# A change to a kernel

A Trainium2 kernel in Tile. Each change is traced through the code before it is run; then its result is given, and at the end why.

## The inputs

From the reference program:

~~~python
kernel_name = 'mk_recurrent_d2_jaxref_r8_ea5fa5'
~~~

The reference program's inputs, by name, type and shape:

~~~text
L0_attn_x: float32 [2, 512, 512]
L0_ffn_gate_w: float32 [512, 8]
L0_ffn_up_w: float32 [512, 1024]
L0_ffn_down_w: float32 [1024, 512]
L0_ffn_fc1_w: float32 [512, 256]
L0_ffn_fc2_w: float32 [256, 512]
L0_ffn_expert_w: float32 [256, 256]
L0_ffn_ln_gamma: float32 [512]
L0_ffn_ln_beta: float32 [512]
L1_attn_norm_w: float32 [512]
L1_attn_in_proj_w: float32 [18560, 512]
L1_attn_conv_w: float32 [10240, 4]
L1_attn_conv_b: float32 [10240]
L1_attn_dt_bias: float32 [128]
L1_attn_A_log: float32 [128]
L1_attn_Dp: float32 [128]
L1_attn_gnorm_w: float32 [8192]
L1_attn_out_proj_w: float32 [512, 8192]
L1_ffn_gate_q: int32 [1792, 512]
L1_ffn_gate_s: float32 [1792, 4]
L1_ffn_up_q: int32 [1792, 512]
L1_ffn_up_s: float32 [1792, 4]
L1_ffn_down_q: int32 [512, 1792]
L1_ffn_down_s: float32 [512, 14]
~~~

## The kernel

This version passes the check below. Parts that the changes do not touch are left out, as marked.

~~~python
from contextlib import ExitStack
import concourse.bass as bass
import concourse.tile as tile
from concourse import mybir
from concourse.masks import make_identity, make_lower_triangular, make_upper_triangular
from concourse._compat import with_exitstack
F32 = mybir.dt.float32
I32 = mybir.dt.int32
AF = mybir.ActivationFunctionType
ALU = mybir.AluOpType
PSUM = bass.MemoryType.PSUM
DRAM = bass.MemoryType.DRAM
P = 128
D = 512
B = 2
S = 512
T = B * S
KD = D // P
NT = T // P
EPS = 1e-5
INT0 = 1024
LAT = 256
TOPK = 6
NH = 128
HP = 64
NG = 8
NST = 128
DIN = NH * HP
KCONV = 4
NCH = S // P
GH = NH // NG
HH = GH // 2
GW = GH * HP
GT = GW // P
I1 = 1792
@with_exitstack
def fused_kernel(
    ctx: ExitStack,
    tc: tile.TileContext,
    x,
# ... lines 41 to 67 left out
):
    nc = tc.nc
    const = ctx.enter_context(tc.tile_pool(name="const", bufs=1, side="left"))
    dram = ctx.enter_context(tc.tile_pool(name="scratch", bufs=1, space=DRAM))
    ident = const.tile([P, P], F32, tag="ident", name="ident")
    make_identity(nc, ident)
    upper = const.tile([P, P], F32, tag="upper", name="upper")
    make_upper_triangular(nc, upper, val=1.0, diag=True)
    after = const.tile([P, P], F32, tag="after", name="after")
    make_lower_triangular(nc, after, val=1.0, diag=False)
    ones = const.tile([P, P], F32, tag="ones", name="ones")
    nc.gpsimd.memset(ones, 1.0)
    acc = [const.tile([P, D], F32, tag=f"acc{rt}", name=f"acc{rt}") for rt in range(NT)]
    x1_d = dram.tile([T, D], F32, tag="x1_d", name="x1_d")
    g1_d = dram.tile([T, D], F32, tag="g1_d", name="g1_d")
    def rows(rt):
        return bass.ts(rt, P)
    def rsqrt(dst, src, scale):
        nc.vector.tensor_scalar(dst, src, scale, EPS, ALU.mult, ALU.add)
        nc.scalar.activation(dst, dst, AF.Sqrt)
        nc.vector.reciprocal(dst, dst)
    def moments(pool, src, mv, name):
        st = pool.tile([P, 6], F32, tag="bnst", name=f"bnst_{name}", bufs=2)
        nc.vector.bn_stats(st, src)
        nc.vector.bn_aggr(mv, st)
    early = ExitStack()
    wring = early.enter_context(tc.tile_pool(name="wring", bufs=6, side="right"))
    def ring(name, dtype=F32):
        return wring.tile([P, 4, 512], dtype, tag="w", name=name)
    x1p = early.enter_context(tc.tile_pool(name="x1", bufs=1, side="right"))
    x1 = [x1p.tile([P, D], F32, tag=f"x{rt}", name=f"x1_{rt}") for rt in range(NT)]
    for rt in range(NT):
        nc.sync.dma_start(x1[rt], x[rows(rt), :])
    with ExitStack() as l0:
        keep = l0.enter_context(tc.tile_pool(name="l0", bufs=1, side="left"))
        psum = l0.enter_context(tc.tile_pool(name="l0ps", bufs=1, space=PSUM))
        def bank(name, shape=(P, 512)):
            return psum.tile(list(shape), F32, tag="mm", name=name, bufs=6)
        f_sb = keep.tile([P, KD, 512], F32, tag="f", name="f_sb")
# ... lines 107 to 114 left out
        fc1_sb = keep.tile([P, KD, LAT], F32, tag="fc1", name="fc1_sb")
        nc.sync.dma_start(fc1_sb, fc1_w.rearrange("(k p) l -> p k l", p=P))
        ex_sb = keep.tile([P, 2, LAT], F32, tag="ex", name="ex_sb")
        nc.sync.dma_start(ex_sb, expert_w.rearrange("(k p) l -> p k l", p=P))
        fc2_sb = keep.tile([P, 2, D], F32, tag="fc2", name="fc2_sb")
        nc.sync.dma_start(fc2_sb, fc2_w.rearrange("(k p) l -> p k l", p=P))
        gw_sb = keep.tile([P, KD, 8], F32, tag="gw", name="gw_sb")
# ... lines 122 to 129 left out
        gam = keep.tile([P, D], F32, tag="gam", name="gam")
        nc.sync.dma_start(gam, ln_gamma.partition_broadcast(P))
        bet = keep.tile([P, D], F32, tag="bet", name="bet")
        nc.sync.dma_start(bet, ln_beta.partition_broadcast(P))
        xnT = keep.tile([P, KD, T], F32, tag="xnT", name="xnT")
        mv0 = keep.tile([P, NT, 2], F32, tag="mv0", name="mv0")
        rs0 = keep.tile([P, NT], F32, tag="rs0", name="rs0")
        for rt in range(NT):
            moments(keep, x1[rt], mv0[:, rt, :], f"a{rt}")
        rsqrt(rs0, mv0[:, :, 1], 1.0)
        for rt in range(NT):
            xn = keep.tile([P, D], F32, tag="xn", name=f"xn{rt}", bufs=2)
# ... lines 142 to 144 left out
            pt = psum.tile([P, KD, P], F32, tag="tr", name=f"xnt{rt}", bufs=2)
# ... lines 146 to 148 left out
        for b in range(B):
            cols = bass.ts(b, S)
            xf, sq = [], []
            for c in range(4):
# ... lines 153 to 161 left out
                xft = keep.tile([P, S], F32, tag=f"xf{c}", name=f"xf{b}_{c}")
                nc.vector.tensor_copy(xft, ps)
                sqt = keep.tile([P, S], F32, tag=f"sq{c}", name=f"sq{b}_{c}")
# ... lines 165 to 168 left out
            for r in range(NCH):
# ... lines 170 to 174 left out
                co = keep.tile([P, D + 2], F32, tag="co", name=f"co{b}_{r}", bufs=2)
                nc.gpsimd.memset(co[:, D : D + 2], -3.0e38)
                nc.vector.tensor_copy(co[:, :D], ps)
                m8 = keep.tile([P, 8], F32, tag="m8", name=f"m8{b}_{r}", bufs=2)
                nc.vector.max(m8, co[:, :D])
                nm = keep.tile([P, 1], F32, tag="nm", name=f"nm{b}_{r}", bufs=2)
                nc.vector.tensor_scalar(nm, m8[:, 0:1], -1.0, None, ALU.mult)
                e8 = keep.tile([P, 8], F32, tag="e8", name=f"e8{b}_{r}", bufs=2)
                zs = keep.tile([P, 1], F32, tag="zs", name=f"zs{b}_{r}", bufs=2)
# ... lines 184 to 186 left out
                mk = keep.tile([P, D + 2], F32, tag="mk", name=f"mk{b}_{r}", bufs=2)
# ... lines 188 to 192 left out
                w = keep.tile([P, D], F32, tag=f"w{r}", name=f"w{b}_{r}")
# ... lines 194 to 197 left out
            for o in range(INT0 // P):
# ... lines 199 to 207 left out
                h = keep.tile([P, S], F32, tag=f"h{o}", name=f"h{b}_{o}")
# ... lines 209 to 211 left out
            xl = keep.tile([P, 2, S], F32, tag="xl", name=f"xl{b}")
# ... lines 213 to 223 left out
            eo = keep.tile([P, 2, S], F32, tag="eo", name=f"eo{b}")
# ... lines 225 to 232 left out
            mvf = keep.tile([P, NCH, 2], F32, tag="mvf", name=f"mvf{b}")
            rsf = keep.tile([P, NCH], F32, tag="rsf", name=f"rsf{b}")
            for r in range(NCH):
# ... lines 236 to 241 left out
                l8 = keep.tile([P, 8], F32, tag="l8", name=f"l8{rt}", bufs=2)
                nc.vector.max(l8, pl)
                rw = keep.tile([P, 1], F32, tag="rw", name=f"rw{rt}", bufs=2)
# ... lines 245 to 250 left out
                f = keep.tile([P, D], F32, tag=f"ff{r}", name=f"ff{rt}")
# ... lines 252 to 273 left out
            wT = keep.tile([P, KD, S], F32, tag="wT", name=f"wT{b}")
            for r in range(NCH):
                pt = psum.tile([P, KD, P], F32, tag="tr", name=f"wt{b}{r}", bufs=2)
# ... lines 277 to 280 left out
            for lo in range(2):
# ... lines 282 to 294 left out
                a_re = keep.tile([P, S], F32, tag=f"sq{re}", name=f"are{b}_{lo}")
                a_im = keep.tile([P, S], F32, tag=f"sq{im}", name=f"aim{b}_{lo}")
                t_re = keep.tile([P, S], F32, tag="tre", name=f"tre{b}_{lo}", bufs=1)
                t_im = keep.tile([P, S], F32, tag="tim", name=f"tim{b}_{lo}", bufs=1)
# ... lines 299 to 308 left out
            for r in range(NCH):
# ... lines 310 to 315 left out
                nc.vector.tensor_tensor(fl[r], fl[r], ps, ALU.mult)
                nc.gpsimd.tensor_tensor(x1[rt], x1[rt], fl[r], ALU.add)
                nc.gpsimd.dma_start(x1_d[rows(rt), :], x1[rt])
    wa = ctx.enter_context(tc.tile_pool(name="wa", bufs=1, side="left"))
    def load_hid(g):
        ts = []
        for h in range(2):
            t = wa.tile([P, KD, 512], F32, tag="wh", name=f"wh{g}_{h}", bufs=3)
            o0 = DIN + g * GW + h * 512
            nc.sync.dma_start(t, in_wT[:, o0 : o0 + 512].rearrange("(k p) o -> p k o", p=P))
            ts.append(t)
        return ts
    def load_bc(g):
        t = wa.tile([P, KD, 2, NST], F32, tag="wbc", name=f"wbc{g}", bufs=2)
        for j in range(2):
            o0 = 2 * DIN + (j * NG + g) * NST
            nc.sync.dma_start(
                t[:, :, j, :], in_wT[:, o0 : o0 + NST].rearrange("(k p) o -> p k o", p=P)
            )
        return t
    with ExitStack() as l1:
        keep = l1.enter_context(tc.tile_pool(name="ffn", bufs=1, side="left"))
        psum = l1.enter_context(tc.tile_pool(name="ffnps", bufs=1, space=PSUM))
        xnT = keep.tile([P, KD, T], F32, tag="xnT", name="xn1T")
        mv1 = keep.tile([P, NT, 2], F32, tag="mv1", name="mv1")
        rs1 = keep.tile([P, NT], F32, tag="rs1", name="rs1")
        for rt in range(NT):
            moments(keep, x1[rt], mv1[:, rt, :], f"b{rt}")
        rsqrt(rs1, mv1[:, :, 1], 1.0)
        for rt in range(NT):
# ... lines 346 to 348 left out
            pt = psum.tile([P, KD, P], F32, tag="tr", name=f"xn1t{rt}", bufs=2)
            for k in range(KD):
                nc.tensor.transpose(pt[:, k, :], acc[rt][:, bass.ts(k, P)], ident)
            nc.scalar.copy(xnT[:, :, rows(rt)], pt)
        def dequant(q_ap, s_ap, n0, n1, name):
            q = ring(f"q_{name}", I32)
            w = ring(f"w_{name}")
            nc.sync.dma_start(q[:, :n0, :n1], q_ap)
            nc.sync.dma_start(w[:, :n0, :n1], s_ap.partition_broadcast(P))
            nc.vector.tensor_tensor(w[:, :n0, :n1], q[:, :n0, :n1], w[:, :n0, :n1], ALU.mult)
            return w
        gl = [keep.tile([P, D], F32, tag=f"g{rt}", name=f"g1_{rt}") for rt in range(NT)]
        i0 = 0
        while i0 < I1:
# ... lines 363 to 378 left out
            it_sb = keep.tile([P, 4, T], F32, tag="it", name=f"it{i0}")
            for i in range(ni):
                for b in range(B):
                    pg = psum.tile([P, S], F32, tag="mm", name=f"pg{i0}{i}{b}", bufs=6)
# ... lines 383 to 390 left out
                    pu = psum.tile([P, S], F32, tag="mm", name=f"pu{i0}{i}{b}", bufs=6)
# ... lines 392 to 402 left out
            for rt in range(NT):
                po = psum.tile([P, D], F32, tag="mm", name=f"pf{i0}{rt}", bufs=6)
# ... lines 405 to 413 left out
        for rt in range(NT):
# ... lines 415 to 419 left out
    mix = ctx.enter_context(tc.tile_pool(name="mix", bufs=1, side="right"))
    hT = mix.tile([P, KD, T], F32, tag="hT", name="hT")
    dt = mix.tile([P, NT, NH], F32, tag="dt", name="dt")
    Af = mix.tile([P, NT, NH], F32, tag="Af", name="Af")
    ea = mix.tile([P, NT, 3, NH], F32, tag="ea", name="ea")
    ddt = ea[:, :, 1, :]
    Dp_b = mix.tile([P, NH], F32, tag="Dp", name="Dp_b")
    nc.sync.dma_start(Dp_b, Dp.partition_broadcast(P))
    cw = mix.tile([P, (DIN + 2 * NG * NST) // P, KCONV], F32, tag="cw", name="cw")
    nc.sync.dma_start(cw, conv_w)
    cb = mix.tile([P, (DIN + 2 * NG * NST) // P], F32, tag="cb", name="cb")
    nc.sync.dma_start(cb, conv_b)
    gn = mix.tile([P, DIN // P], F32, tag="gn", name="gn")
    nc.sync.dma_start(gn, gnorm_w)
    with ExitStack() as pre:
        tmp = pre.enter_context(tc.tile_pool(name="pre", bufs=1, side="left"))
        psum = pre.enter_context(tc.tile_pool(name="preps", bufs=1, space=PSUM))
        nw = tmp.tile([P, KD], F32, tag="nw", name="nw")
        nc.sync.dma_start(nw, norm_w)
        wdt = tmp.tile([P, KD, NH], F32, tag="wdt", name="wdt")
        o0 = 2 * DIN + 2 * NG * NST
        nc.sync.dma_start(wdt, in_wT[:, o0 : o0 + NH].rearrange("(k p) o -> p k o", p=P))
        dtb = tmp.tile([P, NH], F32, tag="dtb", name="dtb")
        nc.sync.dma_start(dtb, dt_bias.partition_broadcast(P))
        A_b = tmp.tile([P, NH], F32, tag="A", name="A_b")
        nc.sync.dma_start(A_b, A_log.partition_broadcast(P))
        nc.scalar.activation(A_b, A_b, AF.Exp)
        nc.vector.tensor_scalar(A_b, A_b, -1.0, None, ALU.mult)
        ssh = tmp.tile([P, NT], F32, tag="ssh", name="ssh")
        for rt in range(NT):
            jk = tmp.tile([P, D], F32, tag="jk", name=f"jkh{rt}", bufs=2)
            nc.scalar.activation(jk, acc[rt], AF.Square, accum_out=ssh[:, rt : rt + 1])
        rsqrt(ssh, ssh, 1.0 / D)
        for rt in range(NT):
            hn = tmp.tile([P, D], F32, tag="jk", name=f"hn{rt}", bufs=2)
            nc.vector.tensor_scalar(hn, acc[rt], ssh[:, rt : rt + 1], None, ALU.mult)
            pt = psum.tile([P, KD, P], F32, tag="tr", name=f"ht{rt}", bufs=2)
# ... lines 457 to 461 left out
        z = tmp.tile([P, NT, NH], F32, tag="z", name="z")
        for rt in range(NT):
            ps = psum.tile([P, NH], F32, tag="dt", name=f"pdt{rt}", bufs=2)
# ... lines 465 to 469 left out
        u = tmp.tile([P, NT, NH], F32, tag="u", name="u")
        v = tmp.tile([P, NT, NH], F32, tag="v", name="v")
        q2 = tmp.tile([P, NT, NH], F32, tag="q2", name="q2")
        nc.scalar.activation(u, z, AF.Abs)
        nc.scalar.activation(u, u, AF.Exp, scale=-1.0)
# ... lines 475 to 477 left out
        nc.vector.tensor_tensor(q2, u, u, ALU.mult)
        nc.vector.tensor_scalar(v, q2, 1.0 / 17, None, ALU.mult)
        for n in range(15, 1, -2):
            nc.vector.scalar_tensor_tensor(v, v, 1.0 / n, q2, ALU.add, ALU.mult)
        nc.vector.scalar_tensor_tensor(u, v, 1.0, u, ALU.add, ALU.mult)
        nc.vector.tensor_scalar(z, z, 0.0, None, ALU.max)
        nc.vector.scalar_tensor_tensor(dt, u, 2.0, z, ALU.mult, ALU.add)
        nc.vector.tensor_tensor(Af, dt, A_b.unsqueeze(1).to_broadcast([P, NT, NH]), ALU.mult)
        for rt in range(NT):
            ps = psum.tile([P, 3, NH], F32, tag="cs", name=f"cs{rt}", bufs=2)
            for j, m in enumerate((upper, after, ones)):
                nc.tensor.matmul(ps[:, j, :], m, Af[:, rt, :], start=True, stop=True)
            nc.scalar.activation(ea[:, rt, :, :], ps, AF.Exp)
        nc.vector.tensor_tensor(ddt, ddt, dt, ALU.mult)
    with ExitStack() as sm:
        wb = sm.enter_context(tc.tile_pool(name="wb", bufs=1, side="left"))
        wk = sm.enter_context(tc.tile_pool(name="wk", bufs=2, side="left"))
        psum = sm.enter_context(tc.tile_pool(name="mixps", bufs=2, space=PSUM))
        def proj_conv(dst, w_of, ct, b, name):
            ps = psum.tile([P, S], F32, tag="pj", name=f"pj{name}")
            for k in range(KD):
                nc.tensor.matmul(
                    ps, w_of(k), hT[:, k, bass.ts(b, S)], start=(k == 0), stop=(k == KD - 1)
                )
            nc.scalar.activation(
                dst, ps, AF.Identity, bias=cb[:, ct : ct + 1], scale=cw[:, ct, KCONV - 1 : KCONV]
            )
            for j in range(1, KCONV):
                nc.vector.scalar_tensor_tensor(
                    dst[:, j:],
                    ps[:, : S - j],
                    cw[:, ct, KCONV - 1 - j : KCONV - j],
                    dst[:, j:],
                    ALU.mult,
                    ALU.add,
                )
            nc.scalar.activation(dst, dst, AF.Silu)
        for g in range(NG):
            wh, wbc = wh_next, wbc_next
            wgt, wo = [], []
            for h in range(2):
                t = wb.tile([P, KD, 512], F32, tag="wg", name=f"wg{g}_{h}", bufs=2)
                o0 = g * GW + h * 512
                nc.sync.dma_start(t, in_wT[:, o0 : o0 + 512].rearrange("(k p) o -> p k o", p=P))
                wgt.append(t)
            for h in range(2):
                t = wb.tile([P, 4, D], F32, tag="wo", name=f"wo{g}_{h}", bufs=2)
                o0 = g * GW + h * 512
                nc.sync.dma_start(t, out_wT[o0 : o0 + 512, :].rearrange("(k p) o -> p k o", p=P))
                for k in range(4):
                    ct = g * GT + h * 4 + k
                    nc.vector.tensor_scalar(
                        t[:, k, :], t[:, k, :], gn[:, ct : ct + 1], None, ALU.mult
                    )
                wo.append(t)
            for b in range(B):
                BT = wk.tile([P, S], F32, tag="BT", name=f"BT{g}{b}", bufs=1)
                CT = wk.tile([P, S], F32, tag="CT", name=f"CT{g}{b}")
                proj_conv(BT, lambda k: wbc[:, k, 0, :], DIN // P + g, b, f"B{g}{b}")
                proj_conv(CT, lambda k: wbc[:, k, 1, :], DIN // P + NG + g, b, f"C{g}{b}")
                pb = psum.tile([P, NCH, P], F32, tag="tr", name=f"pb{g}{b}")
                for c in range(NCH):
                    nc.tensor.transpose(pb[:, c, :], BT[:, bass.ts(c, P)], ident)
                Bs = wk.tile([P, NCH, NST], F32, tag="Bs", name=f"Bs{g}{b}")
                nc.scalar.copy(Bs, pb)
                pc = psum.tile([P, NCH, P], F32, tag="tr", name=f"pc{g}{b}")
                for c in range(NCH):
                    nc.tensor.matmul(
                        pc[:, c, :], BT[:, bass.ts(c, P)], CT[:, bass.ts(c, P)], start=True, stop=True
                    )
                CB = wk.tile([P, NCH, P], F32, tag="CB", name=f"CB{g}{b}")
                nc.vector.tensor_tensor(
                    CB, pc, upper.unsqueeze(1).to_broadcast([P, NCH, P]), ALU.mult
                )
                hid = []
                for t in range(GT):
                    hd = wk.tile([P, S], F32, tag="hid", name=f"hid{g}{b}{t}", bufs=9)
                    proj_conv(
                        hd,
                        lambda k, t=t: wh[t // 4][:, k, bass.ts(t % 4, P)],
                        g * GT + t,
                        b,
                        f"h{g}{b}{t}",
                    )
                    hid.append(hd)
                if b == B - 1 and g + 1 < NG:
                    wh_next = load_hid(g + 1)
                    wbc_next = load_bc(g + 1)
                st = [None, None]
                for c in range(NCH):
                    rt = b * NCH + c
                    ssq = wk.tile([P, 2], F32, tag="ssq", name=f"ssq{g}{rt}")
                    ygT = []
                    for h in range(2):
                        nm = f"{g}_{rt}_{h}"
                        h0 = g * GH + h * HH
                        hs = bass.ds(h0, HH)
                        def per_head(a):
                            return a.unsqueeze(2).to_broadcast([P, HH, HP])
                        def heads(a):
                            return a.rearrange("p (h d) -> p h d", h=HH)
                        px = psum.tile([P, 4, P], F32, tag="tr", name=f"px{nm}")
                        for t in range(4):
                            nc.tensor.transpose(px[:, t, :], hid[h * 4 + t][:, bass.ts(c, P)], ident)
                        pxh = heads(px.rearrange("p t q -> p (t q)"))
                        hc = wk.tile([P, 512], F32, tag="hc", name=f"hc{nm}")
                        nc.vector.tensor_tensor(heads(hc), pxh, per_head(dt[:, rt, hs]), ALU.mult)
                        y = wk.tile([P, 512], F32, tag="y", name=f"y{nm}")
                        nc.vector.tensor_tensor(heads(y), pxh, per_head(Dp_b[:, hs]), ALU.mult)
                        if c < NCH - 1:
                            hcd = wk.tile([P, 512], F32, tag="hcd", name=f"hcd{nm}")
                            nc.vector.tensor_tensor(
                                heads(hcd), pxh, per_head(ddt[:, rt, hs]), ALU.mult
                            )
                        py = psum.tile([P, 512], F32, tag="yy", name=f"py{nm}")
                        for q in range(HH // 4):
                            ar = wk.tile([P, 4, P], F32, tag="ar", name=f"ar{nm}{q}")
                            nc.gpsimd.tensor_tensor(
                                ar,
                                Af[:, rt, h0 + 4 * q : h0 + 4 * q + 4]
                                .unsqueeze(2)
                                .to_broadcast([P, 4, P]),
                                upper.unsqueeze(1).to_broadcast([P, 4, P]),
                                ALU.mult,
                            )
                            pg = psum.tile([P, 4, P], F32, tag="sg", name=f"sg{nm}{q}", bufs=1)
                            nc.tensor.matmul(
                                pg.rearrange("p a i -> p (a i)"),
                                after,
                                ar.rearrange("p a i -> p (a i)"),
                                start=True,
                                stop=True,
                            )
                            lt = wk.tile([P, 4, P], F32, tag="lt", name=f"lt{nm}{q}")
                            nc.scalar.activation(lt, pg, AF.Exp)
                            nc.vector.tensor_tensor(
                                lt, lt, CB[:, c, :].unsqueeze(1).to_broadcast([P, 4, P]), ALU.mult
                            )
                            for a in range(4):
                                cs = bass.ts(4 * q + a, HP)
                                nc.tensor.matmul(
                                    py[:, cs], lt[:, a, :], hc[:, cs], start=True, stop=True
                                )
                        nc.vector.tensor_tensor(y, y, py, ALU.add)
                        if c > 0:
                            po = psum.tile([P, 512], F32, tag="yy", name=f"po{nm}")
                            nc.tensor.matmul(
                                po, CT[:, bass.ts(c, P)], st[h], start=True, stop=True
                            )
                            yo = wk.tile([P, 512], F32, tag="yo", name=f"yo{nm}", bufs=1)
                            nc.vector.tensor_tensor(
                                heads(yo), heads(po), per_head(ea[:, rt, 0, hs]), ALU.mult
                            )
                            nc.gpsimd.tensor_tensor(y, y, yo, ALU.add)
                        if c < NCH - 1:
                            pn = psum.tile([P, 512], F32, tag="yy", name=f"pn{nm}")
                            nc.tensor.matmul(pn, Bs[:, c, :], hcd, start=True, stop=True)
                            sn = wk.tile([P, 512], F32, tag=f"st{h}", name=f"st{nm}")
                            if c == 0:
                                nc.scalar.copy(sn, pn)
                            else:
                                nc.gpsimd.tensor_tensor(
                                    heads(sn), heads(st[h]), per_head(ea[:, rt, 2, hs]), ALU.mult
                                )
                                nc.vector.tensor_tensor(sn, sn, pn, ALU.add)
                            st[h] = sn
                        pg = psum.tile([P, 512], F32, tag="pj", name=f"gt{nm}")
                        for k in range(KD):
                            nc.tensor.matmul(
                                pg,
                                hT[:, k, rows(rt)],
                                wgt[h][:, k, :],
# ... lines 650 to 652 left out
                        sg = wk.tile([P, 512], F32, tag="sgt", name=f"sgt{nm}")
                        nc.scalar.activation(sg, pg, AF.Silu)
                        nc.gpsimd.tensor_tensor(y, y, sg, ALU.mult)
                        nc.scalar.activation(sg, y, AF.Square, accum_out=ssq[:, h : h + 1])
                        pt = psum.tile([P, 4, P], F32, tag="tr", name=f"yt{nm}")
                        for t in range(4):
                            nc.tensor.transpose(pt[:, t, :], y[:, bass.ts(t, P)], ident)
                        yt = wk.tile([P, 4, P], F32, tag="yt", name=f"ygT{nm}", bufs=3)
                        nc.scalar.copy(yt, pt)
                        ygT.append(yt)
                    pf = psum.tile([P, D], F32, tag="of", name=f"of{g}{rt}", bufs=1)
                    for h in range(2):
                        for t in range(4):
                            nc.tensor.matmul(
                                pf,
                                ygT[h][:, t, :],
                                wo[h][:, t, :],
                                start=(h == 0 and t == 0),
                                stop=(h == 1 and t == 3),
                            )
                    rg = wk.tile([P, 1], F32, tag="rg", name=f"rg{g}{rt}")
                    nc.vector.tensor_tensor(rg, ssq[:, 0:1], ssq[:, 1:2], ALU.add)
                    rsqrt(rg, rg, 1.0 / GW)
                    nc.vector.scalar_tensor_tensor(acc[rt], pf, rg, acc[rt], ALU.mult, ALU.add)
                    if g == NG - 1:
                        fx = wk.tile([P, D], F32, tag="hc", name=f"fx{rt}")
                        nc.sync.dma_start(fx, x1_d[rows(rt), :])
                        fg = wk.tile([P, D], F32, tag="hcd", name=f"fg{rt}")
                        nc.sync.dma_start(fg, g1_d[rows(rt), :])
                        nc.gpsimd.tensor_tensor(fg, fg, acc[rt], ALU.mult)
                        nc.gpsimd.tensor_tensor(fx, fx, fg, ALU.add)
                        nc.sync.dma_start(out[rows(rt), :], fx)
def _tables(np):
    n = np.arange(D, dtype=np.float64)
    k = np.concatenate([np.arange(D // 2), [D // 2], np.arange(1, D // 2)]).astype(np.float64)
    ang = 2.0 * np.pi / D * ((n[:, None] * k[None, :]) % D)
    basis = np.where(np.arange(D)[None, :] <= D // 2, np.cos(ang), np.sin(ang))
    a = np.where((k == 0) | (k == D // 2), 1.0, 2.0) / D
    m = np.minimum(n, D - n)
    power = a[:, None] * np.cos(2.0 * np.pi / D * ((k[:, None] * m[None, :]) % D))
    inverse = a[:, None] * basis.T
    return [np.ascontiguousarray(t.astype(np.float32)) for t in (basis, power, inverse)]
def kernel(**inputs):
    import numpy as np
    import concourse.bacc as bacc
    from concourse.bass_utils import run_bass_kernel_spmd
    def get(name):
        return np.asarray(inputs[name])
    def per_partition(a):
        return a.reshape(-1, P, *a.shape[1:]).swapaxes(0, 1)
    laid = {
# ... lines 704 to 731 left out
    for name, a in laid.items():
        a = np.ascontiguousarray(a)
        arrays[f"in_{name}"] = a
        args[name] = nc.dram_tensor(
            f"in_{name}", a.shape, mybir.dt.from_np(a.dtype), kind="ExternalInput"
        ).ap()
    args["out"] = nc.dram_tensor("out_y", (T, D), F32, kind="ExternalOutput").ap()
# ... lines 739 to 743 left out
~~~

## The check

Each version is built for the chip and then run in the instruction-level simulator with its race detector on. The run must end, and the outputs must be finite and agree with the reference within bounds. A version can fail by a data race, a semaphore race, a deadlock, NaN or inf, wrong values, a read of memory that it has not written, or a refusal by the build. The simulator fills memory that was never written with NaN and refuses most reads of bytes that still belong to an earlier tile. Tile gives a tile its slot at its first write; tiles of one tag take their slots in the order in which the code first writes them, while other ready work may be reordered; a deadlock over slots is found when the kernel is built.

## Change 1, to the kernel above

~~~diff
--- before.py
+++ after.py
@@ -33,6 +33,9 @@
 GW = GH * HP
 GT = GW // P
 I1 = 1792
+K_D = 10
+N_AT = 3
+COARSE = 1.5 * 2.0**14
 @with_exitstack
 def fused_kernel(
     ctx: ExitStack,
@@ -320,7 +323,7 @@
     def load_hid(g):
         ts = []
         for h in range(2):
-            t = wa.tile([P, KD, 512], F32, tag="wh", name=f"wh{g}_{h}", bufs=3)
+            t = wa.tile([P, KD, 512], F32, tag="wh", name=f"wh{g}_{h}", bufs=2)
             o0 = DIN + g * GW + h * 512
             nc.sync.dma_start(t, in_wT[:, o0 : o0 + 512].rearrange("(k p) o -> p k o", p=P))
             ts.append(t)
@@ -420,17 +423,40 @@
     mix = ctx.enter_context(tc.tile_pool(name="mix", bufs=1, side="right"))
     hT = mix.tile([P, KD, T], F32, tag="hT", name="hT")
     dt = mix.tile([P, NT, NH], F32, tag="dt", name="dt")
-    Af = mix.tile([P, NT, NH], F32, tag="Af", name="Af")
-    ea = mix.tile([P, NT, 3, NH], F32, tag="ea", name="ea")
-    ddt = ea[:, :, 1, :]
-    Dp_b = mix.tile([P, NH], F32, tag="Dp", name="Dp_b")
-    nc.sync.dma_start(Dp_b, Dp.partition_broadcast(P))
+    ea = mix.tile([P, NT, 2, NH], F32, tag="ea", name="ea")
+    ddt = ea[:, :, 0, :]
+    Dcol = mix.tile([P, DIN // P], F32, tag="Dcol", name="Dcol")
     cw = mix.tile([P, (DIN + 2 * NG * NST) // P, KCONV], F32, tag="cw", name="cw")
     nc.sync.dma_start(cw, conv_w)
     cb = mix.tile([P, (DIN + 2 * NG * NST) // P], F32, tag="cb", name="cb")
     nc.sync.dma_start(cb, conv_b)
     gn = mix.tile([P, DIN // P], F32, tag="gn", name="gn")
     nc.sync.dma_start(gn, gnorm_w)
+    cs_d = dram.tile([2, B, NH, S], F32, tag="cs_d", name="cs_d")
+    ea_d = dram.tile([B, NH, S], F32, tag="ea_d", name="ea_d")
+    at_j = [mix.tile([P, GH // 4, P], F32, tag=f"atj{i}", name=f"at_j{i}") for i in range(2)]
+    at_i = [mix.tile([P, S], F32, tag=f"ati{i}", name=f"at_i{i}") for i in range(N_AT)]
+    for t in at_j:
+        nc.gpsimd.memset(t, 1.0)
+    with ExitStack() as cst:
+        tmp = cst.enter_context(tc.tile_pool(name="cst", bufs=1, side="left"))
+        sel = tmp.tile([32, NCH, P], F32, tag="sel", name="sel")
+        se2 = tmp.tile([32, NCH, P], F32, tag="se2", name="se2")
+        for t, row in ((sel, 0), (se2, 6)):
+            nc.gpsimd.memset(t, -1.0)
+            nc.gpsimd.affine_select(
+                out=t,
+                in_=t,
+                pattern=[[-1, NCH], [0, P]],
+                compare_op=ALU.is_equal,
+                fill=0.0,
+                base=-row,
+                channel_multiplier=1,
+            )
+        nc.gpsimd.tensor_tensor(sel, sel, se2, ALU.add)
+        for t in at_i:
+            for r in range(4):
+                nc.gpsimd.tensor_copy(t[32 * r : 32 * r + 32, :], sel.rearrange("p c i -> p (c i)"))
     with ExitStack() as pre:
         tmp = pre.enter_context(tc.tile_pool(name="pre", bufs=1, side="left"))
         psum = pre.enter_context(tc.tile_pool(name="preps", bufs=1, space=PSUM))
@@ -445,6 +471,11 @@
         nc.sync.dma_start(A_b, A_log.partition_broadcast(P))
         nc.scalar.activation(A_b, A_b, AF.Exp)
         nc.vector.tensor_scalar(A_b, A_b, -1.0, None, ALU.mult)
+        Dp_b = tmp.tile([P, NH // 2, 2], F32, tag="Dp", name="Dp_b")
+        nc.sync.dma_start(Dp_b.rearrange("p t h -> p (t h)"), Dp.partition_broadcast(P))
+        for hh in range(2):
+            ps_ = slice(hh * HP, hh * HP + HP)
+            nc.vector.tensor_copy(Dcol[ps_, :], Dp_b[ps_, :, hh])
         ssh = tmp.tile([P, NT], F32, tag="ssh", name="ssh")
         for rt in range(NT):
             jk = tmp.tile([P, D], F32, tag="jk", name=f"jkh{rt}", bufs=2)
@@ -482,19 +513,38 @@
         nc.vector.scalar_tensor_tensor(u, v, 1.0, u, ALU.add, ALU.mult)
         nc.vector.tensor_scalar(z, z, 0.0, None, ALU.max)
         nc.vector.scalar_tensor_tensor(dt, u, 2.0, z, ALU.mult, ALU.add)
+        Af = tmp.tile([P, NT, NH], F32, tag="z", name="Af")
         nc.vector.tensor_tensor(Af, dt, A_b.unsqueeze(1).to_broadcast([P, NT, NH]), ALU.mult)
         for rt in range(NT):
-            ps = psum.tile([P, 3, NH], F32, tag="cs", name=f"cs{rt}", bufs=2)
-            for j, m in enumerate((upper, after, ones)):
+            ps = psum.tile([P, 2, NH], F32, tag="cs", name=f"cs{rt}", bufs=2)
+            for j, m in enumerate((after, ones)):
                 nc.tensor.matmul(ps[:, j, :], m, Af[:, rt, :], start=True, stop=True)
             nc.scalar.activation(ea[:, rt, :, :], ps, AF.Exp)
         nc.vector.tensor_tensor(ddt, ddt, dt, ALU.mult)
+        Ah = tmp.tile([P, NT, NH], F32, tag="u", name="Ah")
+        nc.vector.tensor_scalar(Ah, Af, COARSE, None, ALU.add)
+        nc.vector.tensor_scalar(Ah, Ah, COARSE, None, ALU.subtract)
+        Al = tmp.tile([P, NT, NH], F32, tag="v", name="Al")
+        nc.vector.tensor_tensor(Al, Af, Ah, ALU.subtract)
+        csT = tmp.tile([P, 2, T], F32, tag="csT", name="csT")
+        for rt in range(NT):
+            ps = psum.tile([P, 2, P], F32, tag="ct", name=f"ct{rt}", bufs=2)
+            for j, a in enumerate((Ah, Al)):
+                nc.tensor.matmul(ps[:, j, :], a[:, rt, :], upper, start=True, stop=True)
+            nc.scalar.copy(csT[:, :, rows(rt)], ps)
+        eaT = tmp.tile([P, T], F32, tag="eaT", name="eaT")
+        nc.vector.tensor_tensor(eaT, csT[:, 0, :], csT[:, 1, :], ALU.add)
+        nc.scalar.activation(eaT, eaT, AF.Exp)
+        for b in range(B):
+            for j in range(2):
+                nc.sync.dma_start(cs_d[j, b], csT[:, j, bass.ts(b, S)])
+            nc.sync.dma_start(ea_d[b], eaT[:, bass.ts(b, S)])
     with ExitStack() as sm:
         wb = sm.enter_context(tc.tile_pool(name="wb", bufs=1, side="left"))
         wk = sm.enter_context(tc.tile_pool(name="wk", bufs=2, side="left"))
-        psum = sm.enter_context(tc.tile_pool(name="mixps", bufs=2, space=PSUM))
+        psum = sm.enter_context(tc.tile_pool(name="mixps", bufs=1, space=PSUM))
         def proj_conv(dst, w_of, ct, b, name):
-            ps = psum.tile([P, S], F32, tag="pj", name=f"pj{name}")
+            ps = psum.tile([P, S], F32, tag="pj", name=f"pj{name}", bufs=2)
             for k in range(KD):
                 nc.tensor.matmul(
                     ps, w_of(k), hT[:, k, bass.ts(b, S)], start=(k == 0), stop=(k == KD - 1)
@@ -512,6 +562,11 @@
                     ALU.add,
                 )
             nc.scalar.activation(dst, dst, AF.Silu)
+        def per_head(a):
+            return a.unsqueeze(2).to_broadcast([P, HH, HP])
+        def heads(a):
+            return a.rearrange("p (h d) -> p h d", h=HH)
+        n_at = 0
         for g in range(NG):
             wh, wbc = wh_next, wbc_next
             wgt, wo = [], []
@@ -531,6 +586,15 @@
                     )
                 wo.append(t)
             for b in range(B):
+                bs = bass.ts(b, S)
+                aj = at_j[(g * B + b) % 2]
+                for r in range(4):
+                    h0 = g * GH + r
+                    for j, row in ((0, 0), (1, 6)):
+                        nc.sync.dma_start(
+                            aj[32 * r + row : 32 * r + row + NCH, :, :],
+                            cs_d[j, b, h0 : h0 + GH - 3 : 4, :].rearrange("q (c j) -> c q j", c=NCH),
+                        )
                 BT = wk.tile([P, S], F32, tag="BT", name=f"BT{g}{b}", bufs=1)
                 CT = wk.tile([P, S], F32, tag="CT", name=f"CT{g}{b}")
                 proj_conv(BT, lambda k: wbc[:, k, 0, :], DIN // P + g, b, f"B{g}{b}")
@@ -538,7 +602,7 @@
                 pb = psum.tile([P, NCH, P], F32, tag="tr", name=f"pb{g}{b}")
                 for c in range(NCH):
                     nc.tensor.transpose(pb[:, c, :], BT[:, bass.ts(c, P)], ident)
-                Bs = wk.tile([P, NCH, NST], F32, tag="Bs", name=f"Bs{g}{b}")
+                Bs = wk.tile([P, NCH, NST], F32, tag="Bs", name=f"Bs{g}{b}", bufs=1)
                 nc.scalar.copy(Bs, pb)
                 pc = psum.tile([P, NCH, P], F32, tag="tr", name=f"pc{g}{b}")
                 for c in range(NCH):
@@ -549,6 +613,7 @@
                 nc.vector.tensor_tensor(
                     CB, pc, upper.unsqueeze(1).to_broadcast([P, NCH, P]), ALU.mult
                 )
+                CB2 = CB.rearrange("p c i -> p (c i)").unsqueeze(1).to_broadcast([P, 2, S])
                 hid = []
                 for t in range(GT):
                     hd = wk.tile([P, S], F32, tag="hid", name=f"hid{g}{b}{t}", bufs=9)
@@ -563,121 +628,138 @@
                 if b == B - 1 and g + 1 < NG:
                     wh_next = load_hid(g + 1)
                     wbc_next = load_bc(g + 1)
-                st = [None, None]
-                for c in range(NCH):
-                    rt = b * NCH + c
-                    ssq = wk.tile([P, 2], F32, tag="ssq", name=f"ssq{g}{rt}")
-                    ygT = []
-                    for h in range(2):
+                yg = []
+                sums = wk.tile([P, S], F32, tag="sums", name=f"sums{g}{b}", bufs=1)
+                for h in range(2):
+                    hs = bass.ds(g * GH + h * HH, HH)
+                    hcs, sts = [], []
+                    for c in range(NCH):
+                        rt = b * NCH + c
                         nm = f"{g}_{rt}_{h}"
-                        h0 = g * GH + h * HH
-                        hs = bass.ds(h0, HH)
-                        def per_head(a):
-                            return a.unsqueeze(2).to_broadcast([P, HH, HP])
-                        def heads(a):
-                            return a.rearrange("p (h d) -> p h d", h=HH)
                         px = psum.tile([P, 4, P], F32, tag="tr", name=f"px{nm}")
                         for t in range(4):
                             nc.tensor.transpose(px[:, t, :], hid[h * 4 + t][:, bass.ts(c, P)], ident)
                         pxh = heads(px.rearrange("p t q -> p (t q)"))
-                        hc = wk.tile([P, 512], F32, tag="hc", name=f"hc{nm}")
+                        hc = wk.tile([P, 512], F32, tag="hc", name=f"hc{nm}", bufs=6)
                         nc.vector.tensor_tensor(heads(hc), pxh, per_head(dt[:, rt, hs]), ALU.mult)
-                        y = wk.tile([P, 512], F32, tag="y", name=f"y{nm}")
-                        nc.vector.tensor_tensor(heads(y), pxh, per_head(Dp_b[:, hs]), ALU.mult)
+                        hcs.append(hc)
                         if c < NCH - 1:
-                            hcd = wk.tile([P, 512], F32, tag="hcd", name=f"hcd{nm}")
+                            hcd = wk.tile([P, 512], F32, tag="hcd", name=f"hcd{nm}", bufs=1)
                             nc.vector.tensor_tensor(
                                 heads(hcd), pxh, per_head(ddt[:, rt, hs]), ALU.mult
                             )
-                        py = psum.tile([P, 512], F32, tag="yy", name=f"py{nm}")
-                        for q in range(HH // 4):
-                            ar = wk.tile([P, 4, P], F32, tag="ar", name=f"ar{nm}{q}")
-                            nc.gpsimd.tensor_tensor(
-                                ar,
-                                Af[:, rt, h0 + 4 * q : h0 + 4 * q + 4]
-                                .unsqueeze(2)
-                                .to_broadcast([P, 4, P]),
-                                upper.unsqueeze(1).to_broadcast([P, 4, P]),
-                                ALU.mult,
-                            )
-                            pg = psum.tile([P, 4, P], F32, tag="sg", name=f"sg{nm}{q}", bufs=1)
-                            nc.tensor.matmul(
-                                pg.rearrange("p a i -> p (a i)"),
-                                after,
-                                ar.rearrange("p a i -> p (a i)"),
-                                start=True,
-                                stop=True,
-                            )
-                            lt = wk.tile([P, 4, P], F32, tag="lt", name=f"lt{nm}{q}")
-                            nc.scalar.activation(lt, pg, AF.Exp)
-                            nc.vector.tensor_tensor(
-                                lt, lt, CB[:, c, :].unsqueeze(1).to_broadcast([P, 4, P]), ALU.mult
-                            )
-                            for a in range(4):
-                                cs = bass.ts(4 * q + a, HP)
-                                nc.tensor.matmul(
-                                    py[:, cs], lt[:, a, :], hc[:, cs], start=True, stop=True
-                                )
-                        nc.vector.tensor_tensor(y, y, py, ALU.add)
-                        if c > 0:
-                            po = psum.tile([P, 512], F32, tag="yy", name=f"po{nm}")
-                            nc.tensor.matmul(
-                                po, CT[:, bass.ts(c, P)], st[h], start=True, stop=True
-                            )
-                            yo = wk.tile([P, 512], F32, tag="yo", name=f"yo{nm}", bufs=1)
-                            nc.vector.tensor_tensor(
-                                heads(yo), heads(po), per_head(ea[:, rt, 0, hs]), ALU.mult
-                            )
-                            nc.gpsimd.tensor_tensor(y, y, yo, ALU.add)
-                        if c < NCH - 1:
-                            pn = psum.tile([P, 512], F32, tag="yy", name=f"pn{nm}")
+                            pn = psum.tile([P, 512], F32, tag="of", name=f"pn{nm}")
                             nc.tensor.matmul(pn, Bs[:, c, :], hcd, start=True, stop=True)
-                            sn = wk.tile([P, 512], F32, tag=f"st{h}", name=f"st{nm}")
+                            sn = wk.tile([P, 512], F32, tag="st", name=f"st{nm}", bufs=5)
                             if c == 0:
                                 nc.scalar.copy(sn, pn)
                             else:
                                 nc.gpsimd.tensor_tensor(
-                                    heads(sn), heads(st[h]), per_head(ea[:, rt, 2, hs]), ALU.mult
+                                    heads(sn), heads(sts[-1]), per_head(ea[:, rt, 1, hs]), ALU.mult
                                 )
                                 nc.vector.tensor_tensor(sn, sn, pn, ALU.add)
-                            st[h] = sn
-                        pg = psum.tile([P, 512], F32, tag="pj", name=f"gt{nm}")
+                            sts.append(sn)
+                    for tt in range(4):
+                        t = h * 4 + tt
+                        ct = g * GT + t
+                        nm = f"{g}_{b}_{t}"
+                        pg = psum.tile([P, S], F32, tag="pj", name=f"gt{nm}", bufs=2)
                         for k in range(KD):
                             nc.tensor.matmul(
                                 pg,
-                                hT[:, k, rows(rt)],
-                                wgt[h][:, k, :],
+                                wgt[h][:, k, bass.ts(tt, P)],
+                                hT[:, k, bs],
                                 start=(k == 0),
                                 stop=(k == KD - 1),
                             )
-                        sg = wk.tile([P, 512], F32, tag="sgt", name=f"sgt{nm}")
+                        sg = wk.tile([P, S], F32, tag="sgt", name=f"sgt{nm}")
                         nc.scalar.activation(sg, pg, AF.Silu)
+                        if t % 2 == 0:
+                            ai = at_i[n_at % N_AT]
+                            n_at += 1
+                            for r in range(4):
+                                nc.sync.dma_start(
+                                    ai[32 * r + 4 : 32 * r + 6, :],
+                                    cs_d[:, b, g * GH + 2 * t + r, :],
+                                )
+                        pd = psum.tile([P, 2, S], F32, tag="sg", name=f"sg{nm}")
+                        for hh in range(2):
+                            k0 = 32 * ((2 * t + hh) % 4)
+                            nc.tensor.matmul(
+                                pd[:, hh, :],
+                                aj[k0 : k0 + K_D, t // 2, :],
+                                ai[k0 : k0 + K_D, :],
+                                start=True,
+                                stop=True,
+                            )
+                        nc.scalar.activation(pd, pd, AF.Exp)
+                        M = wk.tile([P, 2, S], F32, tag="M", name=f"M{nm}")
+                        nc.vector.scalar_tensor_tensor(M, pd, 1.0, CB2, ALU.min, ALU.mult)
+                        py = psum.tile([P, S], F32, tag="yy", name=f"py{nm}", bufs=2)
+                        for c in range(NCH):
+                            for hh in range(2):
+                                nc.tensor.matmul(
+                                    py[hh * HP : hh * HP + HP, bass.ts(c, P)],
+                                    hcs[c][:, bass.ds(tt * P + hh * HP, HP)],
+                                    M[:, hh, bass.ts(c, P)],
+                                    start=True,
+                                    stop=True,
+                                )
+                        y = wk.tile([P, S], F32, tag="y", name=f"y{nm}", bufs=9)
+                        nc.vector.scalar_tensor_tensor(
+                            y, hid[t], Dcol[:, ct : ct + 1], py, ALU.mult, ALU.add
+                        )
+                        eb = wk.tile([P, S - P], F32, tag="eb", name=f"eb{nm}")
+                        for hh in range(2):
+                            nc.sync.dma_start(
+                                eb[hh * HP : hh * HP + HP, :],
+                                ea_d[b, g * GH + 2 * t + hh, P:].partition_broadcast(HP),
+                            )
+                        po = psum.tile([P, S - P], F32, tag="yy", name=f"po{nm}", bufs=2)
+                        for c in range(1, NCH):
+                            nc.tensor.matmul(
+                                po[:, bass.ts(c - 1, P)],
+                                sts[c - 1][:, bass.ts(tt, P)],
+                                CT[:, bass.ts(c, P)],
+                                start=True,
+                                stop=True,
+                            )
+                        yo = wk.tile([P, S - P], F32, tag="yo", name=f"yo{nm}", bufs=1)
+                        nc.vector.tensor_tensor(yo, po, eb, ALU.mult)
+                        nc.gpsimd.tensor_tensor(y[:, P:], y[:, P:], yo, ALU.add)
                         nc.gpsimd.tensor_tensor(y, y, sg, ALU.mult)
-                        nc.scalar.activation(sg, y, AF.Square, accum_out=ssq[:, h : h + 1])
-                        pt = psum.tile([P, 4, P], F32, tag="tr", name=f"yt{nm}")
-                        for t in range(4):
-                            nc.tensor.transpose(pt[:, t, :], y[:, bass.ts(t, P)], ident)
-                        yt = wk.tile([P, 4, P], F32, tag="yt", name=f"ygT{nm}", bufs=3)
-                        nc.scalar.copy(yt, pt)
-                        ygT.append(yt)
-                    pf = psum.tile([P, D], F32, tag="of", name=f"of{g}{rt}", bufs=1)
-                    for h in range(2):
-                        for t in range(4):
-                            nc.tensor.matmul(
-                                pf,
-                                ygT[h][:, t, :],
-                                wo[h][:, t, :],
-                                start=(h == 0 and t == 0),
-                                stop=(h == 1 and t == 3),
-                            )
-                    rg = wk.tile([P, 1], F32, tag="rg", name=f"rg{g}{rt}")
-                    nc.vector.tensor_tensor(rg, ssq[:, 0:1], ssq[:, 1:2], ALU.add)
-                    rsqrt(rg, rg, 1.0 / GW)
-                    nc.vector.scalar_tensor_tensor(acc[rt], pf, rg, acc[rt], ALU.mult, ALU.add)
+                        if t == 0:
+                            nc.scalar.activation(sums, y, AF.Square)
+                        else:
+                            sq = wk.tile([P, S], F32, tag="sq", name=f"sq{nm}", bufs=1)
+                            nc.scalar.activation(sq, y, AF.Square)
+                            nc.gpsimd.tensor_tensor(sums, sums, sq, ALU.add)
+                        yg.append(y)
+                pss = psum.tile([P, NCH], F32, tag="of", name=f"ssq{g}{b}")
+                for c in range(NCH):
+                    nc.tensor.matmul(
+                        pss[:, c : c + 1], sums[:, bass.ts(c, P)], ones[:, 0:1], start=True, stop=True
+                    )
+                rg = wk.tile([P, NCH], F32, tag="rg", name=f"rg{g}{b}")
+                rsqrt(rg, pss, 1.0 / GW)
+                for c in range(NCH):
+                    rt = b * NCH + c
+                    pf = psum.tile([P, D], F32, tag="of", name=f"of{g}{rt}")
+                    for t in range(GT):
+                        nc.tensor.matmul(
+                            pf,
+                            yg[t][:, bass.ts(c, P)],
+                            wo[t // 4][:, t % 4, :],
+                            start=(t == 0),
+                            stop=(t == GT - 1),
+                        )
+                    nc.vector.scalar_tensor_tensor(
+                        acc[rt], pf, rg[:, c : c + 1], acc[rt], ALU.mult, ALU.add
+                    )
                     if g == NG - 1:
-                        fx = wk.tile([P, D], F32, tag="hc", name=f"fx{rt}")
+                        fx = wk.tile([P, D], F32, tag="hcd", name=f"fx{rt}", bufs=1)
                         nc.sync.dma_start(fx, x1_d[rows(rt), :])
-                        fg = wk.tile([P, D], F32, tag="hcd", name=f"fg{rt}")
+                        fg = wk.tile([P, D], F32, tag="sgt", name=f"fg{rt}")
                         nc.sync.dma_start(fg, g1_d[rows(rt), :])
                         nc.gpsimd.tensor_tensor(fg, fg, acc[rt], ALU.mult)
                         nc.gpsimd.tensor_tensor(fx, fx, fg, ALU.add)
~~~

### Trace

1. Hunks in order.
 - Constants `K_D`, `N_AT`, `COARSE`.
 - Tag `wh` goes from 3 slots to 2.
 - `mix`: `Af` and `Dp_b` move out, `ea` shrinks to two planes, `Dcol`, `at_j` (2) and `at_i` (3) are added, with DRAM `cs_d` and `ea_d`; pool `cst` builds `sel`.
 - `pre`: `Dcol` fill, `Af`/`Ah`/`Al` on tags `z`/`u`/`v`, `csT`, `eaT`, stores to DRAM, PSUM tag `ct`.
 - `mixps`: bufs 1 by default; `pj` and `yy` 2, `sg` now `[P, 2, S]`.
 - Main loop: `aj` loads, then per-`h` state chains, per-`t` channel-major outputs, `sums`, `pss`, `pf`; `fx`/`fg` change tags.

2. Does `wh` with two slots lock up? Both tiles of `g` are last read by the `hid` projections at `b == 1`, which stand before `load_hid(g + 1)`. The load therefore waits only on earlier work. Closed.

3. PSUM banks. `mixps`: `pj` 2, `tr` 1, `of` 1, `sg` 4096 bytes = 2, `yy` 2: 8. `preps`: `tr`, `dt`, `cs`, `ct` two each: 8. Both fit exactly.

4. SBUF in `sm`, bytes per partition.
 - `const`: four 512 and eight 2048 = 18432. `wa`: 16384 + 8192 = 24576. `wb`: 32768.
 - `wk`: BT 2048, CT 4096, Bs 2048, CB 4096, hid 18432, sums 2048, hc 12288, hcd 2048, st 10240, sgt 4096, M 8192, y 18432, eb 3072, yo 1536, sq 2048 = 94720; `rg` about 64 when padded.
 - `mix`: hT 16384, dt 4096, ea 8192, Dcol 256, cw 1280, cb 320, gn 256, atj 4096, ati 6144 = 41024.
 - Total 211584. The Trainium skill's SBUF page gives about 208 KiB usable. It fits by about 1,200 bytes, provided that the early right pools close in the omitted lines before `mix`, as the earlier version also needs.

5. `sel`: affine value is `p - c - row`; equality keeps -1, else 0. So `sel` is -1 at p = c and `se2` at p = c + 6; the sum has rows 0-3 and 6-9, with zeros in 4-5. It is copied into every 32-row block of `at_i`. The shifted copy starts at quadrant boundaries. GpSimd cores write partitions other than those read, but dependencies on `sel` are tracked by Tile. The skill does not say that a 32-row shift is illegal for a copy there; this stays a small open risk.

6. Who writes the K=10 rows? `at_j` is set to 1.0 whole, then rows 0-3 get hi and 6-9 get lo; rows 4-5 remain ones. `ai` rows 4-5 get `cs_d[:, b, head, :]`. The product at (j, c·128+i) is `cs_i - cs_j` in chunk c, hi plus lo. No unwritten row is read.

7. Head mapping. `aj` block r, index q holds head `4q + r`. For t=0: heads 0,1 use k0 0,32 and index 0. t=1: heads 2,3 use 64,96, same index. t=7: heads 14,15 use 64,96, index 3. `ai` loads at even t heads 2t..2t+3, at r = head % 4. All agree. The source stride slice `h0 : h0 + 13 : 4` has four rows, destination `[4, 4, 128]`.

8. Can row tiles collide in PSUM? The PSUM page warns about different row tiles in one bank. `hh` 0 and 1 write separate 2 KiB banks of `pd`; the next `pd` waits for the slot until `M` is written. Start partition 96 is a listed row position on the tensor-engine page.

9. `pre` reuse. `z` and `u` are last read in the `dt` line, `v` just before; `Af`, `Ah`, `Al` take their slots after. `Ah`: COARSE lies in [2^14, 2^15), so rounding is to 2^-9, with `Al` the exact remainder. `matmul(a, upper)` gives head-major inclusive sums; `eaT` is their exponential, matching old plane 0. New `ea` planes are `after` and `ones`; `ddt` index 0 and state decay index 1 match.

10. `Dcol`: partitions 0-63 take head 2t, 64-127 head 2t+1, matching 64 channels per head.

11. Outputs. `py[channel, i]` sums `hc[j, channel] * M[j, i]`; `CB` is nonzero only for j ≤ i. Column halves start at 0 and 64, and every column group is a one-matmul group, so clearing bits loses nothing. `po` uses `sts[c - 1]` and `CT`; `eb` holds columns from P on. Gate operands are swapped so that the result is channel-major. `sums` against `ones[:, 0:1]` gives one total per time row, and `rg[:, c]` scales chunk c.

12. Slots in long lives. `hc`: h=0 takes 4 of 6; the third of h=1 waits for h=0's `py`, all earlier. `st`: three per h, five slots. `y`: 8 live of 9; the next b's second waits for the previous `pf`. `hid` likewise waits on reads already written. `of`: `pn`, `pss`, `pf` each are consumed before the next. No cycle is found.

13. Operand rules: `M` reads one PSUM tensor plus `CB2`; `yo` and `y` also have one PSUM input. GpSimd touches only SBUF. ScalarE writes `pd` as fp32. Legal by the PSUM page.

14. Overflow? For j > i, `cs_i - cs_j` is positive and `Exp` may give inf; the old form had a zero sum there. `ALU.min` with 1.0 brings inf to 1, then `CB` is 0, so no NaN and nothing infinite reaches SBUF. Whether an inf occurs in `pd` depends on `A_log` and `dt`, which are not printed; whether it would be refused there is also undecided.

15. DRAM: `cs_d` and `ea_d` are tiles, so their stores precede the loads through tracked dependencies; `at_i` rewrites wait for `pd` readers the same way.

16. Forecast: no certain fault. The riskiest new access is the unmasked `activation(pd, pd, AF.Exp)`, closed by `scalar_tensor_tensor(M, pd, 1.0, CB2, ALU.min, ALU.mult)`; a transient inf is the main way to fail, then the tight SBUF. A pass is the more likely result.

Verdict before the run: it passes the check (chance of passing: 66 in 100).

### Result

The version produced NaN or inf.

~~~text
NonfiniteError: dt.float32@sg0_0_0_2352_set:[[1024, 128], [1, 1024]]_acted has 44959 nonfinite elements, 34.300994873046875%
~~~

## Trying a fix

Step 14 found this overflow: `sg0_0_0` is the first `pd`, a `[128, 1024]` view, and 44959 elements are nonfinite after `Exp`, fewer than the 65024 with j > i. The exponent needs an upper bound of 0 before `Exp`; `ALU.min` in `M` comes too late.

~~~diff
--- before.py
+++ after.py
@@ -693,4 +693,5 @@
                                 stop=True,
                             )
+                        nc.vector.tensor_scalar(pd, pd, 0.0, None, ALU.min)
                         nc.scalar.activation(pd, pd, AF.Exp)
                         M = wk.tile([P, 2, S], F32, tag="M", name=f"M{nm}")
~~~

With every exponent at most 0, `Exp` gives at most 1 and `CB2` still zeroes j > i; kept entries change only by removing positive rounding, which the later minimum removed anyway. The fp32 VectorE write into `pd` is legal, takes no new slot, and is ordered between the matmuls and the activation. SBUF and PSUM totals stay unchanged. The remaining risk is a later fault in values or races that the early stop hid. Chance of passing: 85 in 100.

The patched version passed the check.

The run confirms that bounding `pd` at 0 before `Exp` removes the nonfinite values and that no later fault was hidden behind them in this check; the patched version was not run on a chip. The patch cures the overflow. It adds one VectorE instruction between the `pd` matmuls and `Exp` for each `t`. The `ALU.min` with 1.0 in `M` now has at most a rounding of `Exp` just above 1 to remove. If the nonfinite values were all +inf in entries with j > i, `M` and everything after it keep the values they had without the patch; what the patch changes is that the result of `Exp` in `pd` is finite. No other place needs the bound.

## Why change 1 failed

The rule is that the result of `Exp` must itself be finite. The check lists NaN or inf as a failure, and the message reports the tile as the activation left it, before the min, not an output of the kernel.

The sign follows from the printed code, apart from lines 475 to 477, which are left out: `A_b` is an exponential times -1.0 and `dt` has the form of a softplus, so `Af` is never positive and the sums fall with time. For j > i the exponent is a sum of up to 127 steps with the sign turned, and fp32 overflows above about 88.7. The nonfinite values are likely +inf.

Before the change `ar` was masked by `upper` ahead of the `after` matmul, so those entries were empty sums with exponent 0.

On a chip likely only the checker objects: the Trainium skill's ScalarE page gives +Inf for the exp of +Inf, the min likely turns +inf into 1, and `CB` is 0 there; this was not run on a chip.

The trace in hindsight. Step 14 reached the place and then let it go: "`ALU.min` with 1.0 brings inf to 1, then `CB` is 0, so no NaN and nothing infinite reaches SBUF." It left undecided whether an inf in `pd` would be refused, while the check printed above lists NaN or inf as a failure and names no exemption for PSUM. Step 16 rightly names a transient inf as the main way to fail, but calls the unmasked `Exp` "closed by" a line that runs after it, and forecasts a pass.

Step 14 also left the overflow open because `A_log` and `dt` are not printed. The sign of `A_b` follows from the printed code and that of `dt` from its form as a softplus, and a mean step of about 0.7 in the size of `Af` over 127 positions already passes 88.7. The exact magnitude was not printed, but this was the leading risk and deserved the forecast.

The recounted sums of steps 3 and 4 (8 banks, 211584 bytes) hold, and the patched version passed with both unchanged.

To carry over. When a change moves a causal mask from before an `Exp` to after it, work out the sign and reach of the exponent in the masked half, and ask whether the `Exp` result itself stays finite, since a later min does not help where the checker refuses the result of the `Exp` itself.
